# A change to a kernel

A Trainium2 kernel in raw Bass. Each change is traced through the code before it is run; then its result is given, and at the end why.

## The inputs

From the reference program:

~~~python
kernel_name = 'mk_decoder_postln_d2_seqx_r8_577a51'
~~~

The reference program's inputs, by name, type and shape:

~~~text
x: float32 [8, 256, 128]
ctx_1024: float32 [8, 512, 128]
L0_attn_ln_att_g: float32 [128]
L0_attn_ln_att_b: float32 [128]
L0_attn_ln_ffn_g: float32 [128]
L0_attn_ln_ffn_b: float32 [128]
L0_attn_att_time_decay: float32 [128]
L0_attn_att_time_first: float32 [128]
L0_attn_att_mix_k: float32 [128]
L0_attn_att_mix_v: float32 [128]
L0_attn_att_mix_r: float32 [128]
L0_attn_att_wk: float32 [128, 128]
L0_attn_att_wv: float32 [128, 128]
L0_attn_att_wr: float32 [128, 128]
L0_attn_att_wo: float32 [128, 128]
L0_attn_ffn_mix_k: float32 [128]
L0_attn_ffn_mix_r: float32 [128]
L0_attn_ffn_wk: float32 [128, 512]
L0_attn_ffn_wv: float32 [512, 128]
L0_attn_ffn_wr: float32 [128, 128]
L0_xattn_q_w: float32 [128, 128]
L0_xattn_k_w: float32 [128, 128]
L0_xattn_norm_w: float32 [128]
L0_xattn_gate_w: float32 [128, 128]
L0_xattn_gate_b: float32 [128]
L0_ffn_Wr: float32 [8, 128]
L0_ffn_W1: float32 [8, 128, 512]
L0_ffn_b1: float32 [8, 512]
L0_ffn_Wo: float32 [512, 128]
L0_ffn_bo: float32 [128]
L0_ffn_gamma: float32 [128]
L0_ffn_beta: float32 [128]
L1_attn_W_attn: float32 [128, 384]
L1_attn_b_attn: float32 [384]
L1_attn_W_proj: float32 [128, 128]
L1_attn_b_proj: float32 [128]
L1_xattn_Wq: float32 [1024, 128]
L1_xattn_bq: float32 [1024]
L1_xattn_Wk: float32 [1024, 128]
L1_xattn_bk: float32 [1024]
L1_xattn_Wv: float32 [1024, 128]
L1_xattn_bv: float32 [1024]
L1_xattn_Wo: float32 [128, 1024]
L1_ffn_Wr: float32 [128, 8]
L1_ffn_br: float32 [8]
L1_ffn_W1: float32 [8, 128, 512]
L1_ffn_b1: float32 [8, 512]
L1_ffn_W2: float32 [8, 512, 128]
L1_ffn_b2: float32 [8, 128]
~~~

## The kernel

This version passes the check below. Parts that the changes do not touch are left out, as marked.

~~~python
from contextlib import ExitStack
import concourse.bass as bass
from concourse import mybir
F32 = mybir.dt.float32
BF16 = mybir.dt.bfloat16
U32 = mybir.dt.uint32
ALU = mybir.AluOpType
ACT = mybir.ActivationFunctionType
AX = mybir.AxisListType
P = 128
D = 128
BATCH, SEQ, CTX = 8, 256, 512
GROUP = 2
# ... lines 14 to 19 left out
LIN = 512
HT = LIN // P
# ... lines 22 to 35 left out
R_LNG, R_LNB, R_FLNG, R_FLNB, R_DECAY, R_FIRST, R_MK, R_MV, R_MR, R_FMK, R_FMR, R_NORMW = range(12)
# ... lines 37 to 40 left out
R_B2 = R_B1 + E * HT
R_XBV = R_B2 + E
N_COL = R_XBV + PAIRS
V_GATEB, V_BV, V_BO, V_BPROJ, V_GAMMA, V_BETA, V_NORMW = range(7)
V_BR = 7 * D
N_ROW = V_BR + E
# ... lines 47 to 60 left out
):
    with ExitStack() as stack:
        def sb(name, shape, dt=F32):
            return stack.enter_context(nc.sbuf_tensor(name, shape, dt))
# ... lines 65 to 68 left out
        fwv = sb("fwv", [P, HT, D])
        fwr = sb("fwr", [P, D])
        qw, kw, gw_raw = (sb(n, [P, D]) for n in ("qw", "kw", "gw_raw"))
        qk_fold = sb("qk_fold", [P, D])
# ... lines 73 to 78 left out
        wo0 = sb("wo0", [P, HT, D])
# ... lines 80 to 84 left out
        w2b = sb("w2b", [P, E, HT, D])
        col_rows = sb("col_rows", [N_COL, D])
        cols = sb("cols", [P, N_COL])
# ... lines 88 to 95 left out
        xbv_out = sb("xbv_out", [P, D])
# ... lines 97 to 99 left out
        before = sb("before", [P, P], BF16)
# ... lines 101 to 115 left out
        class Carve:
            def __init__(self):
                self.at = 0
            def __call__(self, *shape, parts=P):
                n = 1
                for k in shape:
# ... lines 122 to 125 left out
                if len(shape) == 2:
                    return view.rearrange("p (a b) -> p a b", b=shape[1])
                if len(shape) == 3:
                    return view.rearrange("p (a b c) -> p a b c", b=shape[1], c=shape[2])
                return view
        setup, att_c, sparse_c, cross_c, mix_c = (Carve() for _ in range(5))
# ... lines 132 to 153 left out
        big = sb("big", [P, HT, TOK])
        big2 = sb("big2", [P, HT, TOK])
# ... lines 156 to 177 left out
        SP_ = [sparse_c(2 * QUAD, P) for _ in range(2)]
        spT = [sparse_c(2 * TOK) for _ in range(3)]
# ... lines 180 to 198 left out
        kv_more = sb("kv_more", [P, HT, TOK])
# ... lines 200 to 203 left out
        kv_arena = [(cross_c(CTX), cross_c(CTX), cross_c(CTX), cross_c(CTX)) for _ in range(2)]
        KV_HOMES = {
            0: (as_row(X0), qpT[:, :], as_row(nTok), as_row(alpha)),
            1: tuple(big2[:, i, :] for i in range(HT)),
# ... lines 208 to 210 left out
            4: tuple(big[:, i, :] for i in range(HT)),
            5: kv_arena[1],
            6: tuple(kv_more[:, i, :] for i in range(HT)),
# ... lines 214 to 229 left out
        hid = mix_c(2, HT, GROUP * CAP)
# ... lines 231 to 241 left out
        ps = stack.enter_context(nc.psum_tensor("ps", [P, 8, 512], F32))
        def bank(i):
            return ps[:, i, :]
        def tiles(i):
            return ps[:, i, :].rearrange("p (t d) -> p t d", t=TT)
# ... lines 247 to 257 left out
        wT_ps = semaphore("wT_ps")
        wT_sb = semaphore("wT_sb")
        cols_ready = semaphore("cols_ready")
# ... lines 261 to 272 left out
        kf_ps, kf_relu, kf_ready = semaphore("kf_ps"), semaphore("kf_relu"), semaphore("kf_ready")
# ... lines 274 to 277 left out
        ctxT_ps, ctxT_ready = semaphore("ctxT_ps"), semaphore("ctxT_ready")
# ... lines 279 to 305 left out
        o_ps, context_ready = semaphore("o_ps"), semaphore("context_ready")
        wo_ps, wo_added = semaphore("wo_ps"), semaphore("wo_added")
        r1_ps, e1_arg, e1_exp = semaphore("r1_ps"), semaphore("e1_arg"), semaphore("e1_exp")
        two_hot, pos_ps, disp_ready = semaphore("two_hot"), semaphore("pos_ps"), semaphore("disp_ready")
        comb_ready, combT_ps, combT_ready = semaphore("comb_ready"), semaphore("combT_ps"), semaphore("combT_ready")
        xb_ps, xb_ready = semaphore("xb_ps"), semaphore("xb_ready")
        hid_ps, hid_ready = semaphore("hid_ps"), semaphore("hid_ready")
        y_ps, y_ready = semaphore("y_ps"), semaphore("y_ready")
        ysl_ps, ysl_ready, comb_ps = semaphore("ysl_ps"), semaphore("ysl_ready"), semaphore("comb_ps")
        def one_row(v):
            return v.rearrange("(a n) -> a n", a=1)
        def half(w, n):
            return w.rearrange("(t p) n -> p t n", p=P)
        loads = [
            (qw[:, :], q_w), (kw[:, :], k_w), (gw_raw[:, :], gate_w), (wr0_raw[:, :], m0_wr),
            (xw_raw[:, 0, :, :], half(x1_wq, D)), (xw_raw[:, 1, :, :], half(x1_wk, D)),
            (xw_raw[:, 2, :, :], half(x1_wv, D)),
            (xw_raw[:, 3, :, :], x1_wo.rearrange("p (j f) -> p j f", f=P)),
        ]
        layer_loads = [
            (w1a[:, :, :], m0_w1.rearrange("e c h -> c e h")), (wo0[:, :, :], half(m0_wo, D)),
            (wattn[:, :], a1_w), (wproj[:, :], a1_wp), (wr1[:, :], m1_wr),
            (w1b[:, :, :], m1_w1.rearrange("e c h -> c e h")),
        ] + [(w2b[:, e, :, :], half(m1_w2[e, :, :], D)) for e in range(E)]
        first_rows = []
        for row, v in ((R_LNG, ln_att_g), (R_LNB, ln_att_b), (R_FLNG, ln_ffn_g), (R_FLNB, ln_ffn_b),
                       (R_DECAY, time_decay), (R_FIRST, time_first), (R_MK, mix_k), (R_MV, mix_v),
                       (R_MR, mix_r), (R_FMK, ffn_mix_k), (R_FMR, ffn_mix_r), (R_NORMW, norm_w)):
            first_rows.append((col_rows[row:row + 1, :], one_row(v)))
        N_FIRST = len(first_rows)
        mix_loads = [(wk[:, :], att_wk), (wv[:, :], att_wv), (wr[:, :], att_wr)]
        rec_loads = [
            (col_rows[R_BATT:R_BATT + 2, :], a1_b[0:2 * D].rearrange("(j p) -> j p", p=P)),
            (col_rows[R_BQ:R_BQ + PAIRS, :], x1_bq.rearrange("(j p) -> j p", p=P)),
            (col_rows[R_BK:R_BK + PAIRS, :], x1_bk.rearrange("(j p) -> j p", p=P)),
            (col_rows[R_B1:R_B1 + E * HT, :], m1_b1.rearrange("e (h p) -> (e h) p", p=P)),
            (col_rows[R_B2:R_B2 + E, :], m1_b2),
            (col_rows[R_XBV:R_XBV + PAIRS, :], x1_bv.rearrange("(j p) -> j p", p=P)),
            (wo[:, :], att_wo), (fwk[:, :], ffn_wk), (fwv[:, :, :], half(ffn_wv, D)), (fwr[:, :], ffn_wr),
        ]
        for i, v in enumerate((gate_b, a1_b[2 * D:3 * D], m0_bo, a1_bp, m0_gamma, m0_beta, norm_w)):
            loads.append((rows[0:1, i * D:(i + 1) * D], one_row(v)))
        loads.append((rows[0:1, V_BR:V_BR + E], one_row(m1_br)))
        def col(i):
            return cols[:, i:i + 1]
        weight_turns = [([col_rows[0:N_FIRST, :]], cols[:, 0:N_FIRST]), ([col_rows[:, :]], cols[:, N_FIRST:N_COL])]
        for w in range(4):
            for g in range(0, PAIRS, 4):
                weight_turns.append(([xw_raw[:, w, g + i, :] for i in range(4)], xwT[:, w, g:g + 4, :]))
        weight_turns.append(([gw_raw[:, :]], gwT[:, :]))
        weight_turns.append(([wr0_raw[:, :]], wr0T[:, :]))
        N_TURNS = len(weight_turns)
        broadcast_rows = [(rows[0:1, lo:min(lo + 512, N_ROW)], row_bc[:, lo:min(lo + 512, N_ROW)])
# ... lines 359 to 364 stand in the diff
        out_v = out.rearrange("(i b) (t p) d -> i p (b t) d", b=GROUP, p=P)
        ctx_v = ctx_in.rearrange("(i b) (t p) d -> i p (b t) d", b=GROUP, p=P)
        def at(view, it):
            if isinstance(it, int):
                return view[it, :, :, :]
            return view[bass.ds(it, 1), :, :, :].squeeze(0)
        block = stack.enter_context(nc.Block())
        @block.sync
        def _(sp):
            def load_x(it):
                sp.dma_start(X0[:, :, :], at(x_v, it)).then_inc(x_loaded, 16)
            def load_ctx(it):
                sp.dma_start(ctx[:, :, :], at(ctx_v, it)).then_inc(ctx_loaded, 16)
            def store(it):
                sp.wait_ge(out_ready, it * GROUP + GROUP)
                sp.dma_start(at(out_v, it), Y[:, :, :]).then_inc(out_stored, 16)
            load_x(0)
            for dst, src in mix_loads:
                sp.dma_start(dst, src).then_inc(mix_loaded, 16)
            for dst, src in rec_loads:
                sp.dma_start(dst, src).then_inc(rec_loaded, 16)
            for dst, src in loads:
                sp.dma_start(dst, src).then_inc(weights_loaded, 16)
            load_ctx(0)
            sp.dma_start(b1_rest, m0_b1).then_inc(b1_loaded, 16)
            for dst, src in layer_loads:
                sp.dma_start(dst, src).then_inc(layers_loaded, 16)
            sp.wait_ge(b1_split, 1)
            sp.dma_start(b1_parts[E:2 * E, :], b1_mid[:, :]).then_inc(b1_placed, 16)
            sp.dma_start(b1_parts[2 * E:3 * E, :], b1_low[:, :]).then_inc(b1_placed, 16)
            with sp.Fori(0, ITERS - 1) as it:
                sp.wait_ge(o_ps, it * (PAIRS * GROUP) + GROUP)
                load_x(it + 1)
                sp.wait_ge(o_ps, it * (PAIRS * GROUP) + 4 * GROUP)
                load_ctx(it + 1)
                store(it)
            for seq in range(GROUP):
                r = slice(seq * QT, (seq + 1) * QT)
                sp.wait_ge(out_ready, (ITERS - 1) * GROUP + seq + 1)
                sp.dma_start(at(out_v, ITERS - 1)[:, r, :], Y[:, r, :]).then_inc(out_stored, 16)
            sp.wait_ge(out_stored, 16 * (ITERS + 1) + 1)
        @block.tensor
        def _(pe):
            def keep_awake(b, count):
                for _ in range(count):
                    pe.transpose(ps[:, b, 2 * P:3 * P], ident[:, :], ident[:, :])
            def turn_seq(src, b, seq):
                for t in range(seq * QT, (seq + 1) * QT):
                    last = pe.transpose(ps[:, b, t * P:(t + 1) * P], src[:, t, :], ident[:, :])
                return last
            def turn(src, b):
                for seq in range(GROUP):
                    last = turn_seq(src, b, seq)
                return last
            def turn_x(it, n, between=0):
                for seq in range(GROUP):
                    if seq:
                        keep_awake(6, between)
                    pe.wait_ge(layer_done, it * (LAYERS * GROUP) + (n - 1) * GROUP + seq + 1)
                    turn_seq(X, XT_BANKS[n - 1][seq], seq).then_inc(xT_ps, 1)
            def turned_x_read(it, n, seq=GROUP - 1):
                pe.wait_ge(xT_ready, (it * LAYERS + n - 1) * GROUP + seq + 1)
            def token_major(b, lhs, w):
                for t in range(TT):
                    last = pe.matmul(ps[:, b, t * D:(t + 1) * D], lhs[:, t * P:(t + 1) * P], w, start=True, stop=True)
                return last
            def token_major_seq(b, lhs, w, seq):
                for t in range(seq * QT, (seq + 1) * QT):
                    last = pe.matmul(ps[:, b, t * D:(t + 1) * D], lhs[:, t * P:(t + 1) * P], w, start=True, stop=True)
                return last
# ... lines 435 to 448 stand in the diff
                                         stop=(j == PAIRS - 1))
                else:
                    row = broadcast_rows[i - 1][0]
                    last = pe.matmul(ps[:, b, 0:row.shape[1]], ones[0:1, :], row, start=True, stop=True)
                last.then_inc(wT_ps, 1)
            pe.wait_ge(ident_ready, 1)
            keep_awake(5, 20)
            pe.wait_ge(rows_loaded, 16 * len(first_rows))
            set_up(0)
            def turn_ctx(n, b):
                pe.wait_ge(ctx_loaded, n * 16 + 16)
                for g in range(2):
                    for i in range(4):
                        last = pe.transpose(ps[:, b + g, i * P:(i + 1) * P], ctx[:, 4 * g + i, :], ident[:, :])
                    last.then_inc(ctxT_ps, 1)
            def rec_turn(n, k, b):
                for seq in range(GROUP):
                    pe.wait_ge(xhat_ready, n * (2 * GROUP) + (k - 1) * GROUP + seq + 1)
                    last = turn_seq(NHAT, b, seq)
                last.then_inc(hT_ps, 1)
            def rec_project(n, i, b):
                z, w = ((zk, wk), (zv, wv), (zr, wr))[i]
                if i == 0:
                    pe.wait_ge(mix_ready, n * 3 + 1)
                else:
                    pe.wait_ge(vr_mix_ready, n * 2 + i)
                pe.matmul(bank(b), w[:, :], z[:, :, :], start=True, stop=True).then_inc(kvr_ps, 1)
            def rec_attend(n):
                pe.wait_ge(wkv_ready, n + 1)
                token_major(4, rec[:, :, :].rearrange("p b s -> p (b s)"), wo[:, :]).then_inc(att_ps, 1)
            def rec_widen(n, h):
                if h == 0:
                    pe.wait_ge(mix_ready, n * 3 + 2)
                if h == 3:
                    pe.wait_ge(kf_relu, n * HT + 1)
                pe.matmul(bank((6, 7, 5, 6)[h]), fwk[:, h * P:(h + 1) * P], zk[:, :, :], start=True, stop=True)\
                    .then_inc(kf_ps, 1)
            def rec_gate(n):
                pe.wait_ge(mix_ready, n * 3 + 3)
# ... lines 488 to 496 stand in the diff
            def first_turn(k):
                pe.wait_ge(xhat_ready, 2 * k - 1)
                turn_seq(NHAT, 5, 0).then_inc(half_turned, 1)
                pe.wait_ge(xhat_ready, 2 * k)
                turn_seq(NHAT, 4, 1).then_inc(hT_ps, 1)
            def first_keys(seq):
                if seq == 0:
                    pe.wait_ge(half_ready, 1)
                    pe.wait_ge(mix_ready, 1)
                else:
                    pe.wait_ge(hT_ready, 1)
                o = ps[:, 6 + seq, seq * SEQ:(seq + 1) * SEQ]
                pe.matmul(o, own_w[0], hT[:, seq, 1:SEQ + 1], start=True, stop=False)
                return pe.matmul(o, past_w[0], hT[:, seq, 0:SEQ], start=False, stop=True)
            def first_project(w, b):
                pe.wait_ge(vr_mix_ready, w)
                pe.matmul(bank(b), own_w[w], hT[:, :, 1:SEQ + 1], start=True, stop=False)
                pe.matmul(bank(b), past_w[w], hT[:, :, 0:SEQ], start=False, stop=True).then_inc(kvr_ps, 1)
            def first_recurrent(n):
                first_turn(1)
                first_keys(0).then_inc(half_key_ps, 1)
                first_keys(1).then_inc(kvr_ps, 1)
                first_project(1, 5)
                first_project(2, 4)
                pe.wait_ge(rec_loaded, 16 * len(rec_loads))
                set_up(1)
                pe.wait_ge(kvr_ready, 2)
                keep_awake(5, 26)
# ... lines 525 to 541 stand in the diff
                rec_narrow(n, 0)
                rec_narrow(n, 1)
                project_v(5, 3, 1)
                pe.wait_ge(consts_ready, 1)
            def memory(it):
                project_k(6, 1, 0)
                pe.wait_ge(rf_ready, it + 1)
                project_v(6, 7, 0)
                turn_x(it, 1)
                project_k(6, 5, 1)
                pe.wait_ge(xw_ready, it + 1)
                pe.matmul(bank(3), qk_fold[:, :], OT[:, :], start=True, stop=True).then_inc(qp_ps, 1)
                keys_read(it, 6, 0)
                for seq in range(GROUP):
                    pe.wait_ge(nhat_ready, it * GROUP + seq + 1)
                    last = turn_seq(NHAT, 1, seq)
                last.then_inc(nT_ps, 1)
                pe.wait_ge(qp_ready, it + 1)
                def context_logits(t):
                    b, base = t // QT, 2 * (t % 2)
                    pe.matmul(bank(base), qpT[:, t * P:(t + 1) * P], ctxT[:, b * CTX:(b + 1) * CTX], start=True, stop=True)
                def own_logits(t):
                    b, tq, base = t // QT, t % QT, 2 * (t % 2)
                    nk = (tq + 1) * P
                    q = qpT[:, t * P:(t + 1) * P]
                    k0 = b * SEQ + nk - P
                    if tq:
                        pe.matmul(ps[:, base + 1, 0:nk - P], q, nT[:, b * SEQ:k0], start=True, stop=True)
                    pe.matmul(ps[:, base + 1, nk - P:nk], ident_bf[:, :], causal[:, :], start=True, stop=False)
                    pe.matmul(ps[:, base + 1, nk - P:nk], q, nT[:, k0:k0 + P], start=False, stop=True)\
                        .then_inc(lg_ps, 1)
                def turn_probs(t):
                    pe.wait_ge(lg_exp, it * TT + t + 1)
                    if t == 0:
                        keys_read(it, 6, 1)
                    lo = 0 if t == TT - 1 else 4 * 512
                    for k in range(KT + t % QT + 1):
                        last = pe.transpose(psf[:, lo + k * P:lo + (k + 1) * P],
                                            prob[:, t % 2, k * P:(k + 1) * P], ident[:, :])
                    last.then_inc(pT_ps, 1)
                def values(t):
                    b, tq = t // QT, t % QT
                    if t == 0:
                        values_read(it, 6, 1)
                        pe.wait_ge(ntok_ready, it + 1)
                    if t == QT:
                        pe.wait_ge(gate_sum, it + 1)
                    if t < TT - 1:
                        pe.wait_ge(pT_ready, it * (TT - 1) + t + 1)
                    else:
                        pe.wait_ge(pT_last, it + 1)
                    n = KT + tq + 1
                    for k in range(n):
                        v = ctx[:, b * KT + k, :] if k < KT else nTok[:, b * QT + k - KT, :]
# ... lines 596 to 618 left out
                project_k(7, 2, 0)
                project_k(7, 3, 1)
                project_v(7, 4, 0)
                project_v(7, 5, 1)
                project_k(0, 1, 0)
            def mixture_top1(it):
                turn_x(it, 2)
                keys_read(it, 7, 0)
                project_k(0, 2, 1)
# ... lines 628 to 638 left out
                project_k(2, 7, 0)
# ... lines 640 to 649 left out
                project_k(3, 4, 0)
# ... lines 651 to 654 left out
                for e in range(E):
# ... lines 656 to 658 left out
                    for h in range(HT):
# ... lines 660 to 664 left out
                    if 0 <= h < HT:
# ... lines 666 to 670 left out
                pe.wait_ge(inter_ready, it * HT + HT)
                for t in range(TT):
                    o = ps[:, 1 + t // QT, t * D:(t + 1) * D]
                    for h in range(HT):
                        last = pe.matmul(o, big[:, h, t * P:(t + 1) * P], wo0[:, h, :], start=(h == 0), stop=(h == HT - 1))
                    if t % QT == QT - 1:
                        last.then_inc(moe_ps, 1)
                project_k(1, 3, 0)
                project_k(1, 4, 1)
                project_v(1, 5, 0)
                project_v(1, 6, 1)
                project_k(4, 7, 0)
                keys_read(it, 1, 0)
                project_k(4, 3, 1)
# ... lines 685 to 690 left out
            def project_k(j, b, seq):
                pe.matmul(bank(b), xwT[:, 1, j, :], ctxT[:, seq * CTX:(seq + 1) * CTX], start=True, stop=True)\
                    .then_inc(k_ps, 1)
# ... lines 694 to 703 left out
            def sparse_attention(it):
# ... lines 705 to 801 left out
                keep_awake(5, 5)
# ... lines 803 to 826 left out
                project_k(2, 4, 1)
                project_k(3, 5, 1)
                project_v(2, 7, 0)
            def cross_attention(it, more_groups=True):
# ... lines 831 to 859 left out
                def values(j, seq):
                    if seq:
                        pe.wait_ge(context_ready, it * (PAIRS * GROUP) + j * GROUP + 1)
                    elif j:
# ... lines 864 to 921 left out
                for j in range(PAIRS):
                    for t in range(TT):
# ... lines 924 to 927 left out
                        elif j + 1 < PAIRS:
# ... lines 929 to 933 left out
                keep_awake(6, 34)
            def mixture_top2(it, more=True):
                turn_x(it, 5, between=4)
                keep_awake(6, 3)
# ... lines 938 to 943 left out
                if more:
                    turn_ctx(it + 1, 5)
                    keep_awake(4, 4)
                    for seq in range(GROUP):
                        pe.wait_ge(ctxT_ready, (it + 1) * 2 + seq + 1)
                        project_k(5, 3 + seq, seq)
                else:
                    keep_awake(6, 32)
# ... lines 952 to 962 left out
                else:
                    keep_awake(6, 18)
# ... lines 965 to 983 left out
                def up(e):
                    for h in range(HT):
# ... lines 986 to 988 left out
                def down(e):
# ... lines 990 to 992 left out
                    for h in range(HT):
                        last = pe.matmul(ps[:, 2 + e % 2, 0:W], w2b[:, e, h, :], hid[:, e % 2, h, :],
                                         start=(h == 0), stop=(h == HT - 1))
# ... lines 996 to 998 left out
                up(0)
                for e in range(E):
                    if e + 1 < E:
                        up(e + 1)
                    if more and e == 0:
                        rec_attend(it + 1)
                    down(e)
                    if e == 0:
                        turn_comb()
                    if more and e == 1:
                        pe.wait_ge(combT_ready, it + 1)
                        rec_turn(it + 1, 2, 5)
                    if more and 3 <= e < 3 + HT // 2:
                        rec_widen(it + 1, 2 * (e - 3))
                        rec_widen(it + 1, 2 * (e - 3) + 1)
                    if more and e == 5:
                        rec_gate(it + 1)
                    if more and e == 6:
                        rec_narrow(it + 1, 0)
                if more:
                    rec_narrow(it + 1, 1)
                else:
                    keep_awake(0, 3)
                pe.wait_ge(y_ready, it * E + E)
                for b in range(GROUP):
                    for k in range(SB):
                        n = min(P, SLOTS - k * P)
                        last = pe.transpose(ps[0:n, b, k * D:(k + 1) * D], yT[:, b, k * P:k * P + n], ident[:, :])
                    last.then_inc(ysl_ps, 1)
                pe.wait_ge(combT_ready, it + 1)
                for t in range(TT):
                    b, chunks = t // QT, list(range(SB))
                    if t % QT == 0:
                        pe.wait_ge(ysl_ready, it * GROUP + b + 1)
                    else:
                        chunks.reverse()
                    for k in chunks:
                        n = min(P, SLOTS - k * P)
                        last = pe.matmul(ps[:, 4 - b, t * D:(t + 1) * D], combT[0:n, k, t * P:(t + 1) * P],
                                         ySl[0:n, b, k, :], start=(k == chunks[0]), stop=(k == chunks[-1]))
                    if t % QT == QT - 1:
                        last.then_inc(comb_ps, 1)
            def group(it, more=True):
                memory(it)
                mixture_top1(it)
                sparse_attention(it)
                cross_attention(it, more)
                mixture_top2(it, more)
            first_recurrent(0)
            for it in range(ITERS):
                group(it, more=it < ITERS - 1)
        @block.scalar
        def _(act):
            def copy(dst, src):
# ... lines 1053 to 1065 stand in the diff
            set_up(0)
            act.wait_ge(wT_sb, 1)
            act.activation(decay_e[:, :], col(R_DECAY), ACT.Exp).then_inc(cols_ready, 1)
            def x_turned(it, n):
                for seq in range(GROUP):
                    act.wait_ge(xT_ps, (it * LAYERS + n - 1) * GROUP + seq + 1)
                    r = slice(seq * SEQ, (seq + 1) * SEQ)
                    copy(XT[:, r], ps[:, XT_BANKS[n - 1][seq], r]).then_inc(xT_ready, 1)
            def ctx_turned(n, b):
                for g in range(2):
                    act.wait_ge(ctxT_ps, n * 2 + g + 1)
                    copy(ctxT[:, g * 512:(g + 1) * 512], bank(b + g)).then_inc(ctxT_ready, 1)
            def rec_turned(n, k, b, scale, shift):
                act.wait_ge(hT_ps, n * 2 + k)
                act.activation(hT[:, :, 1:SEQ + 1], seqs(b), ACT.Identity, bias=col(shift), scale=col(scale))\
                    .then_inc(hT_ready, 1)
            def rec_projected(n, i, b):
                act.wait_ge(kvr_ps, n * 3 + i + 1)
                copy((kS, vS)[i][:, :, :], seqs(b)).then_inc(kvr_ready, 1)
            def rec_exp(n, i):
                act.wait_ge(wkv_arg, n * 4 + i + 1)
                if i in (0, 3):
                    shift = decay_w[:, 0:1] if i == 0 else col(R_FIRST)
                    act.activation(ex[i][:, :, :], ex[i][:, :, :], ACT.Exp, bias=shift).then_inc(wkv_exp, 1)
                else:
                    act.activation(ex[i][:, :, :], ex[i][:, :, :], ACT.Exp).then_inc(wkv_exp, 1)
            def rec_receptance(n, b):
                act.wait_ge(kvr_ps, n * 3 + 3)
                act.activation(rS[:, :, :], seqs(b), ACT.Sigmoid).then_inc(kvr_ready, 1)
            def rec_rectify(n, h):
                act.wait_ge(kf_ps, n * HT + h + 1)
                act.activation(big[:, h, :], bank((6, 7, 5, 6)[h]), ACT.Relu).then_inc(kf_relu, 1)
            def rec_gated(n):
                act.wait_ge(rf_ps, n + 1)
                act.activation(rf[:, :, :], tiles(7), ACT.Sigmoid).then_inc(rf_ready, 1)
            def first_turned(k, scale, shift):
                for seq, turned, done in ((0, half_turned, half_ready), (1, hT_ps, hT_ready)):
                    act.wait_ge(turned, k)
                    act.activation(hT[:, seq, 1:SEQ + 1], ps[:, 5 - seq, seq * SEQ:(seq + 1) * SEQ], ACT.Identity,
                                   bias=col(shift), scale=col(scale)).then_inc(done, 1)
            def first_key(seq):
                return copy(kS[:, seq, :], ps[:, 6 + seq, seq * SEQ:(seq + 1) * SEQ])
            def first_recurrent(n):
                first_turned(1, R_LNG, R_LNB)
                act.wait_ge(half_key_ps, 1)
                first_key(0).then_inc(half_key_ready, 1)
                act.wait_ge(kvr_ps, 1)
                first_key(1).then_inc(kvr_ready, 1)
                rec_exp(n, 0)
                rec_exp(n, 1)
                rec_projected(n, 1, 5)
# ... lines 1117 to 1131 stand in the diff
                rec_gated(n)
                context_values(n, 5, 3, 1)
            def keys(it, j, b, seq):
                act.wait_ge(k_ps, it * (2 * PAIRS) + K_ORDER.index((j, seq)) + 1)
                act.activation(keys_of(j, seq), bank(b), ACT.Identity, bias=col(R_BK + j)).then_inc(k_ready, 1)
            def context_values(it, j, b, seq):
                act.wait_ge(vx_ps, it * (2 * PAIRS) + V_ORDER.index((j, seq)) + 1)
                copy(values_of(j, seq), tiles(b)).then_inc(vx_ready, 1)
            def memory(it):
                act.activation(decay_e[:, :], col(R_DECAY), ACT.Exp)
                for seq in range(GROUP):
                    act.wait_ge(layer_done, it * (LAYERS * GROUP) + seq + 1)
                    for t in range(seq * QT, (seq + 1) * QT):
                        last = act.activation(alpha[:, t, :], X[:, t, :], ACT.Square, scale=float(D) ** -0.5,
                                              accum_out=ssq[:, t:t + 1])
                    last.then_inc(ssq_ready, 1)
                act.wait_ge(xT_ps, it * (LAYERS * GROUP) + GROUP)
                act.activation(OT[:, :], bank(0), ACT.Identity, scale=col(R_NORMW)).then_inc(xw_ready, 1)
                keys(it, 6, 1, 0)
                copy(XT[:, :], bank(0)).then_inc(xT_ready, GROUP)
                act.wait_ge(qp_ps, it + 1)
                copy(qpT[:, :], bank(3)).then_inc(qp_ready, 1)
                act.wait_ge(nT_ps, it + 1)
                act.activation(nT[:, :], bank(1), ACT.Identity, scale=col(R_NORMW)).then_inc(nT_ready, 1)
                keys(it, 6, 5, 1)
                context_values(it, 6, 7, 0)
                def exps(t):
                    n = CTX + (t % QT + 1) * P
                    act.wait_ge(lg_max, it * TT + t + 1)
                    lo = 2 * (t % 2) * 512
                    act.activation(prob[:, t % 2, 0:n], psf[:, lo:lo + n], ACT.Exp, bias=nmax[:, t:t + 1],
                                   scale=lg_scale[:, t:t + 1], accum_out=rsum[:, 0, t:t + 1]).then_inc(lg_exp, 1)
                exps(0)
                context_values(it, 6, 6, 1)
                exps(1)
                for t in range(TT - 1):
                    n = CTX + (t % QT + 1) * P
                    act.wait_ge(pT_ps, it * TT + t + 1)
                    copy(probT[:, 0, 0:n], psf[:, 4 * 512:4 * 512 + n]).then_inc(pT_ready, 1)
                    if t + 2 < TT:
                        exps(t + 2)
                    if t == QT:
                        act.wait_ge(gate_sum, it + 1)
                        act.activation(alpha[:, :, :], alpha[:, :, :], ACT.Sigmoid).then_inc(alpha_ready, 1)
                keys(it, 7, 2, 0)
                keys(it, 7, 3, 1)
                context_values(it, 7, 4, 0)
                context_values(it, 7, 5, 1)
                keys(it, 0, 1, 0)
            def mixture_top1(it):
                x_turned(it, 2)
                keys(it, 0, 2, 1)
                context_values(it, 0, 5, 0)
                context_values(it, 0, 6, 1)
# ... lines 1186 to 1189 left out
                for h, b in enumerate((5, 6, 7, 0)):
                    act.wait_ge(pre_ps, it * HT + h + 1)
# ... lines 1192 to 1300 left out
            def mixture_top2(it, more=True):
# ... lines 1302 to 1322 left out
                def relu(e):
                    act.wait_ge(hid_ps, it * E + e + 1)
                    for h in range(HT):
                        last = act.activation(hid[:, e % 2, h, :], ps[:, e % 2, h * W:(h + 1) * W], ACT.Relu,
                                              bias=col(R_B1 + e * HT + h))
                    last.then_inc(hid_ready, 1)
                relu(0)
                for e in range(E):
# ... lines 1331 to 1338 left out
                    if more and e == 1:
                        rec_turned(it + 1, 2, 5, R_FLNG, R_FLNB)
                    if more and 3 <= e < 3 + HT // 2:
# ... lines 1342 to 1362 left out
        def _(pool):
# ... lines 1364 to 1383 left out
            def masks():
# ... lines 1385 to 1389 left out
                for dst, src in ((ident_bf, ident), (causal, causal_f), (before, before_f), (iota_e, iota_ei),
                                 (iota_c, iota_ci)):
                    pool.tensor_copy(dst[:, :], src[:, :])
                pool.drain()
            def expert_rows():
                select(pick_f[:, :, :], ALU.not_equal, 1.0, 0, [[-1, E], [0, P]], 1)
                pool.drain()
                pool.tensor_copy(pick[:, :, :], pick_f[:, :, :]).then_inc(consts_ready, 1)
# ... lines 1398 to 1481 left out
                if it == 0:
                    pool.wait_ge(onehot_ready, 1)
                    split_biases()
                rstd_of(it, 2)
                rstd_of(it, 3)
                def keys_of_tile(n):
                    t = SP_ORDER[n]
                    pool.tensor_tensor(km[n % 2].rearrange("p (i k) -> p i k", i=QUAD),
                                       kT[:, t * P:(t + 1) * P].unsqueeze(1).to_broadcast([P, QUAD, P]),
                                       quad_mask[:, :].unsqueeze(2).to_broadcast([P, QUAD, P]), ALU.mult)\
                        .then_inc(km_ready, 1)
                pool.wait_ge(km_first, it + 1)
                for b in range(GROUP):
                    k0 = b * SEQ + P - CB
                    last = pool.tensor_tensor(far_keys[:, b, :].rearrange("p (h c) -> p h c", c=CB),
                                              kT[:, k0:k0 + CB].unsqueeze(1).to_broadcast([P, NH, CB]),
                                              head_mask[:, :].unsqueeze(2).to_broadcast([P, NH, CB]), ALU.mult)
                last.then_inc(far_keys_ready, 1)
                keys_of_tile(1)
                pool.wait_ge(v_ready, it + 1)
                by_head = "p t (h d) -> p t h d"
                for i in range(QUAD):
                    last = pool.tensor_tensor(VQ[i].rearrange(by_head, h=NH), V[:, :, :].rearrange(by_head, h=NH),
                                              quad_heads[:, i:i + 1, :].unsqueeze(3).to_broadcast([P, TT, NH, HD]),
                                              ALU.mult)
                last.then_inc(vq_ready, 1)
                pool.wait_ge(s_ps, it * UNITS + 2)
                keys_of_tile(2)
                pool.tensor_tensor(NHAT[:, :, :], X[:, :, :], bproj_bc[:, :].unsqueeze(1).to_broadcast([P, TT, D]),
                                   ALU.add).then_inc(base_ready, 1)
                pool.wait_ge(s_ps, it * UNITS + 4)
                keys_of_tile(3)
                rstd_of(it, 4)
                if more:
                    rec_rstd(it + 1, 1)
                    rec_token_change(it + 1)
                    rec_value_mix()
                    rec_key_differences(it + 1)
                    rec_weighted_values(it + 1)
                    rec_own_differences(it + 1)
                    rec_own_values(it + 1)
                    rec_numerator(it + 1)
                rstd_of(it, 5)
                if more:
                    rec_numerator_gated(it + 1)
                    rec_rstd(it + 1, 2)
                if more:
                    rec_rstd(it + 1, 3)
                else:
                    rstd_of(it, 6)
            rec_rstd(0, 1)
            masks()
            pool.wait_ge(den_ready, 1)
# ... lines 1535 to 1542 stand in the diff
                group(it, more=it < ITERS - 1)
        @block.vector
        def _(dve):
            def tiles_of(seq):
                return range(seq * QT, (seq + 1) * QT)
            def half_of(view, seq):
                return view[:, seq * QT:(seq + 1) * QT, :]
            def moments(src, seq):
                for t in tiles_of(seq):
                    dve.bn_stats(bn[:, t, 0:6], src[:, t, :])
                dve.drain()
                for t in tiles_of(seq):
                    last = dve.bn_aggr(mv[:, t, :], bn[:, t, :])
                return last
            def normalised(src, dst, seq):
                for t in tiles_of(seq):
                    last = dve.tensor_scalar(dst[:, t, :], src[:, t, :], mv[:, t, 0:1], rstd[:, t:t + 1],
                                             ALU.subtract, ALU.mult)
                return last
            def layer_norm(it, n, prepare, src, dst, done):
                for seq in range(GROUP):
                    prepare(seq)
                    moments(src, seq).then_inc(var_ready, 1)
                for seq in range(GROUP):
                    dve.wait_ge(rstd_ready, it * (LNS * GROUP) + (n - 1) * GROUP + seq + 1)
                    normalised(src, dst, seq).then_inc(done, 1)
            def rec_normalised(n, k, src, dst, done, last_use=None):
                for seq in range(GROUP):
                    if last_use is not None:
                        last_use(seq)
                    dve.wait_ge(rrstd_ready, n * (RNS * GROUP) + (k - 1) * GROUP + seq + 1)
                    normalised(src, dst, seq).then_inc(done, 1)
            def token_change():
                dve.tensor_tensor(dT[:, :, :], hT[:, :, 1:SEQ + 1], hT[:, :, 0:SEQ], ALU.subtract)
                dve.drain()
            def token_shift(z, r, done):
                for b in range(GROUP):
                    last = dve.scalar_tensor_tensor(out=z[:, b, :], in0=dT[:, b, :], scalar=col(r),
                                                    in1=hT[:, b, 0:SEQ], op0=ALU.mult, op1=ALU.add)
                last.then_inc(done, 1)
            dve.memset(hT[:, :, 0:1], 0.0).then_inc(out_stored, 1)
            dve.memset(bn[:, :, 6:8], 0.0)
            dve.memset(bn_eps, 1e-5 * D)
            dve.memset(o_max[:, :, 0:1], -1e38)
            dve.memset(p_num[:, :, 0:1], 0.0)
            dve.memset(q_den[:, :, 0:1], 0.0)
            dve.memset(w_bc[:, :], 0.0)
            def rec_first_moments(n):
                dve.wait_ge(x_loaded, n * 16 + 16)
                for seq in range(GROUP):
                    moments(X0, seq).then_inc(rvar_ready, 1)
            def rec_first_normalised(n):
                rec_normalised(n, 1, X0, NHAT, xhat_ready)
            def rec_key_mix(n):
# ... lines 1597 to 1631 left out
            def rec_second_norm(n):
                dve.wait_ge(att_ps, n + 1)
                for seq in range(GROUP):
                    dve.tensor_tensor(half_of(X1, seq), half_of(X0, seq), half_of(tiles(4), seq), ALU.add)
# ... lines 1636 to 1643 left out
            def rec_feed(n, last_use_of_x=None):
                for h in range(HT):
                    dve.wait_ge(kf_relu, n * HT + h + 1)
                    dve.tensor_tensor(big2[:, h, :], big[:, h, :], big[:, h, :], ALU.mult).then_inc(kf_ready, 1)
                dve.tensor_tensor(X1[:, :, :], X1[:, :, :], X0[:, :, :], ALU.add)
                dve.wait_ge(rf_ready, n + 1)
                for seq in range(GROUP):
                    dve.wait_ge(ffn_ps, n * GROUP + seq + 1)
                    h = half_of(rf, seq)
                    dve.tensor_tensor(h, h, half_of(tiles(5 + seq), seq), ALU.mult)
# ... lines 1654 to 1674 left out
            def other_columns():
                dve.wait_ge(wT_sb, 2)
# ... lines 1677 to 1707 left out
            def memory(it):
# ... lines 1709 to 1718 left out
                for t in range(TT):
# ... lines 1720 to 1725 left out
                    if t == 1:
                        dve.wait_ge(gate_ps, it + 1)
                        dve.tensor_tensor(alpha[:, :, :], tiles(7), gate_bc[:, :].unsqueeze(1).to_broadcast([P, TT, D]),
# ... lines 1729 to 1751 left out
            def mixture_top1(it):
# ... lines 1753 to 1775 left out
                for seq in range(GROUP):
                    dve.wait_ge(moe_ps, it * GROUP + seq + 1)
                    dve.tensor_tensor(half_of(Y, seq), half_of(NHAT, seq), half_of(tiles(1 + seq), seq), ALU.add)
# ... lines 1779 to 1793 left out
            def sparse_attention(it):
# ... lines 1795 to 1821 left out
                def add_attention(seq):
                    dve.wait_ge(proj_ps, it * GROUP + seq + 1)
                    dve.tensor_tensor(half_of(Y, seq), half_of(NHAT, seq), half_of(tiles(1 + seq), seq), ALU.add)
# ... lines 1825 to 1841 left out
                dve.tensor_tensor(V[:, :, :], tiles(7), bv_bc[:, :].unsqueeze(1).to_broadcast([P, TT, D]), ALU.add)
# ... lines 1843 to 1864 left out
            def cross_attention(it, more_groups=True):
# ... lines 1866 to 1883 left out
                def row_max_ahead(j, t, h):
                    if t + 2 < TT:
                        row_max(j, 2 * (t + 2) + h)
                    elif j + 1 < PAIRS:
# ... lines 1888 to 1925 left out
                dve.tensor_tensor(X1[:, :, :], X[:, :, :], xbv_out[:, :].unsqueeze(1).to_broadcast([P, TT, D]), ALU.add)
# ... lines 1927 to 1941 left out
            def mixture_top2(it, more=True):
# ... lines 1943 to 1988 left out
                def add_mixture(seq):
                    dve.wait_ge(comb_ps, it * GROUP + seq + 1)
                    dve.tensor_tensor(half_of(Y, seq), half_of(X, seq), half_of(tiles(4 - seq), seq), ALU.add)
# ... lines 1992 to 2030 left out
def kernel(**inputs):
# ... lines 2032 to 2037 left out
    for name in _INS:
        a = _np.ascontiguousarray(inputs[name])
        arrays[f"in_{name}_dram"] = a
        args.append(nc.dram_tensor(f"in_{name}_dram", a.shape, _mybir.dt.from_np(a.dtype), kind="ExternalInput").ap())
# ... lines 2042 to 2045 left out
~~~

## The check

Each version is built for the chip and then run in the instruction-level simulator with its race detector on. The run must end, and the outputs must be finite and agree with the reference within bounds. A version can fail by a data race, a semaphore race, a deadlock, NaN or inf, wrong values, a read of memory that it has not written, or a refusal by the build. The simulator fills memory that was never written with NaN and refuses most reads of bytes that still belong to an earlier tile.

## Change 1, to the kernel above

~~~diff
--- before.py
+++ after.py
@@ -359,6 +359,9 @@
                           for lo in range(0, N_ROW, 512)]
         own_w, past_w = ([kv_more[:, i, w * D:(w + 1) * D] for w in range(3)] for i in range(2))
         N_SETUP = N_TURNS + 2 + len(broadcast_rows)
+        first_row = N_TURNS + 1
+        SETUP_ORDER = [*range(0, 5), first_row, *range(5, 8), *range(first_row + 1, N_SETUP - 1),
+                       *range(8, N_TURNS + 1), N_SETUP - 1]
         SETUP_BANKS = 4
         XT_BANKS = ((0, 0), (0, 7), (0, 2), (0, 2), (0, 2))
         x_v = x.rearrange("(i b) (t p) d -> i p (b t) d", b=GROUP, p=P)
@@ -435,14 +438,15 @@
             def set_up(n):
                 if n >= SETUP_BANKS:
                     pe.wait_ge(wT_sb, n - SETUP_BANKS + 1)
-                b, i = n % SETUP_BANKS, n - N_TURNS
-                if n < N_TURNS:
-                    for g, src in enumerate(weight_turns[n][0]):
+                b, step = n % SETUP_BANKS, SETUP_ORDER[n]
+                i = step - N_TURNS
+                if step < N_TURNS:
+                    for g, src in enumerate(weight_turns[step][0]):
                         k = src.shape[0]
                         last = pe.transpose(ps[:, b, g * P:g * P + k], src, ident[0:k, 0:k])
                 elif i == 0:
                     last = pe.matmul(ps[:, b, 0:D], qw[:, :], kw[:, :], start=True, stop=True)
-                elif n == N_SETUP - 1:
+                elif step == N_SETUP - 1:
                     pe.wait_ge(cols_ready, 4)
                     for j in range(PAIRS):
                         last = pe.matmul(ps[:, b, 0:D], xbv_wide[:, j, :], xwT[:, 3, j, :], start=(j == 0),
@@ -488,9 +492,11 @@
                 pe.wait_ge(kf_relu, n * HT + 2)
                 token_major(7, zr[:, :, :].rearrange("p b s -> p (b s)"), fwr[:, :]).then_inc(rf_ps, 1)
             def rec_narrow(n, seq):
-                pe.wait_ge(kf_ready, n * HT + HT)
+                pe.wait_ge(kf_ready, n * HT + HT - 1)
                 for t in range(seq * QT, (seq + 1) * QT):
                     for h in range(HT):
+                        if seq == 0 and t == 0 and h == HT - 1:
+                            pe.wait_ge(kf_ready, n * HT + HT)
                         last = pe.matmul(ps[:, 5 + seq, t * D:(t + 1) * D], big2[:, h, t * P:(t + 1) * P],
                                          fwv[:, h, :], start=(h == 0), stop=(h == HT - 1))
                 last.then_inc(ffn_ps, 1)
@@ -525,17 +531,16 @@
                 pe.wait_ge(weights_loaded, 16 * len(loads))
                 for i in range(2, N_SETUP - 1):
                     set_up(i)
-                keep_awake(5, 14)
                 rec_attend(n)
                 set_up(N_SETUP - 1)
                 pe.wait_ge(wT_sb, N_SETUP)
                 turn_ctx(n, 2)
-                for seq in range(GROUP):
-                    pe.wait_ge(ctxT_ready, n * 2 + seq + 1)
-                    project_k(5, seq, seq)
+                pe.wait_ge(ctxT_ready, n * 2 + 1)
+                project_k(5, 0, 0)
                 first_turn(2)
+                pe.wait_ge(ctxT_ready, n * 2 + 2)
+                project_k(5, 1, 1)
                 project_v(5, 2, 0)
-                keep_awake(3, 8)
                 for h in range(HT):
                     rec_widen(n, h)
                 rec_gate(n)
@@ -1053,13 +1058,13 @@
                 return act.activation(dst, src, ACT.Copy)
             def set_up(n):
                 act.wait_ge(wT_ps, n + 1)
-                b = n % SETUP_BANKS
-                if n >= N_TURNS:
-                    dst = ([qk_fold[:, :]] + [d for _, d in broadcast_rows] + [xbv_out[:, :]])[n - N_TURNS]
+                b, step = n % SETUP_BANKS, SETUP_ORDER[n]
+                if step >= N_TURNS:
+                    dst = ([qk_fold[:, :]] + [d for _, d in broadcast_rows] + [xbv_out[:, :]])[step - N_TURNS]
                     src = ps[:, b, 0:dst.shape[1]]
                 else:
-                    srcs, dst = weight_turns[n]
-                    src = tiles(b) if len(srcs) == 4 else ps[:, b, (N_FIRST if n == 1 else 0):srcs[0].shape[0]]
+                    srcs, dst = weight_turns[step]
+                    src = tiles(b) if len(srcs) == 4 else ps[:, b, (N_FIRST if step == 1 else 0):srcs[0].shape[0]]
                 copy(dst, src).then_inc(wT_sb, 1)
             for dst, src in first_rows:
                 act.dma_start(dst, src).then_inc(rows_loaded, 16)
@@ -1117,15 +1122,15 @@
                 rec_exp(n, 2)
                 rec_exp(n, 3)
                 rec_receptance(n, 4)
-                for i in range(1, N_TURNS + 1):
-                    set_up(i)
+                set_up(1)
+                act.wait_ge(wT_sb, 2)
                 copy(xbv_wide, cols[:, R_XBV:R_XBV + PAIRS].unsqueeze(2).to_broadcast([P, PAIRS, P])).then_inc(cols_ready, 1)
-                for i in range(N_TURNS + 1, N_SETUP):
+                for i in range(2, N_SETUP):
                     set_up(i)
                 ctx_turned(n, 2)
+                first_turned(2, R_FLNG, R_FLNB)
                 for seq in range(GROUP):
                     keys(n, 5, seq, seq)
-                first_turned(2, R_FLNG, R_FLNB)
                 context_values(n, 5, 2, 0)
                 for h in range(HT):
                     rec_rectify(n, h)
@@ -1535,8 +1540,8 @@
             rec_numerator(0)
             rec_numerator_gated(0)
             head_constants()
+            expert_rows()
             rec_rstd(0, 2)
-            expert_rows()
             pool.wait_ge(wT_sb, N_SETUP)
             rec_rstd(0, 3)
             for it in range(ITERS):
~~~

### Trace

1. Hunks in order.
   - Tables: adds `first_row` and `SETUP_ORDER`, the step performed at each set-up position.
   - PE `set_up`: bank and waits go by position `n`, operands by `step`.
   - `rec_narrow`: first wait drops to `kf_ready` HT-1, with a second wait at HT; banks 5 and 6, `big2`.
   - PE `first_recurrent`: removes `keep_awake(5, 14)` and `keep_awake(3, 8)`; `project_k(5, 1, 1)` moves behind `first_turn(2)`; banks 0 to 5.
   - ACT `set_up`: same remapping into `qk_fold`, `row_bc`, `xbv_out`, `xwT`, `gwT`, `wr0T` and `cols`.
   - ACT `first_recurrent`: the `xbv_wide` copy moves to just after position 1, with a new wait; `first_turned(2)` moves ahead of `keys`.
   - Pool: `expert_rows()` moves ahead of `rec_rstd(0, 2)`.

2. Is `SETUP_ORDER` a permutation of the right length? Pair indices 0 to 7 appear in the `project_k` calls, and the turn loop steps by 4, so PAIRS is 8. `weight_turns` has 2 + 4*2 + 2 = 12 entries. `N_ROW` is 896 + E, so there are two broadcast pieces and `N_SETUP` is 16. `first_row` is 13. The list is 0,1,2,3,4,13,5,6,7,14,8,9,10,11,12,15. That is sixteen entries, each step once.

3. Do PE and ACT agree on each position?
   - n=1 is step 1 on both sides, and ACT takes columns from `N_FIRST` by `step == 1`.
   - n=5 is step 13, i=1. PE uses `broadcast_rows[0]`; ACT's list index 1 is that piece's destination.
   - n=9 is step 14, i=2: `broadcast_rows[1]` against list index 2.
   - n=14 is step 12, i=0: `qk_fold` on both.
   - n=15 is step 15, i=3: `xbv_out`, the last entry.
   - Four-source steps 2 to 9 still read `tiles(b)`, and the 512-wide row output fills one bank exactly.

   The operands match.

4. Do banks recycle safely? Position 5 uses bank 1 and PE waits `wT_sb` 2, so position 1 has been copied out. Position 15 uses bank 3 and waits 12, so position 11 is out. ACT alone increments `wT_sb` in the printed code, one per position in order. The rule depends on n, not on the step, so the permutation leaves it intact.

5. Are the sources ready at the earlier positions? Position 5 reads `rows`, loaded under `weights_loaded`, and `pe.wait_ge(weights_loaded, 16 * len(loads))` stands before position 2. It also reads `ones`, whose writer is in omitted lines. PE has already taken `ident_ready`, `kvr_ready` 2 and `rec_loaded` there. The only waits between positions 5 and 13 were on ACT's set-up copies, and ACT's printed sequence there has no wait other than `wT_ps`. Moving the row earlier therefore drops no edge to a DVE or Pool writer.

6. The last set-up reads `xwT[:, 3, j, :]` for j=0..7, made by steps 8 and 9. Formerly `cols_ready` 4 included an ACT increment issued after all turns, which covered them. That increment now comes after position 1 only. What covers steps 8 and 9? They sit at positions 10 and 11. PE executes `pe.wait_ge(wT_sb, n - SETUP_BANKS + 1)` with n=15, value 12, so positions 0 to 11 are complete. Step 9 is exactly the twelfth copy. The cover is tight, with no spare position, but sufficient.

7. `xbv_wide` reads `cols[:, R_XBV:...]`, written by the immediately preceding ACT copy. Can it be stale? The added `act.wait_ge(wT_sb, 2)` waits for that copy's completion. The Vector and Scalar read-after-write warning in the Trainium skill's VectorE page is met by this wait. Could ACT wait on itself for ever? PE's position 1 precedes `wT_sb`-dependent work and needs only `rec_loaded`, so no. PE's reader at position 15 still waits `cols_ready` 4. The storage behind `xbv_wide` is declared in omitted lines; an overlay on raw weights cannot be judged.

8. Does the earlier increment let some `cols_ready` wait be met by a different producer? The DVE side, `other_columns`, begins at `wT_sb` 2. In the old order ACT's increment followed copies waiting only on `wT_ps`, and PE's positions 2 to 12 waited only on ACT. DVE's wait for `wT_sb` 2 did not by itself order its increments with it. The printed wait is for 4. Other waits are not printed.

9. `rec_narrow`, n=0. Seq 0, t=0: h=0,1,2 follow `kf_ready` 3, and DVE increments once per h in order, so `big2[:, 0..2]` exist. Before h=3 it waits 4. t=1 and seq 1 come later on PE, so they inherit 4. For n=1 the values are 7 and 8, by the same arithmetic.
   Is bank 5 free at `kf_ready` 3? Its rectifier reader is h=2 in `(6, 7, 5, 6)`, and `kf_relu` 3 precedes `kf_ready` 3. Bank 6 is still read for h=3, but PE writes it only in seq 1, after 4. Holding a wait inside an open accumulation group changes no written bits in bank 5, since no other matmul intervenes.

10. PE order in the first group. `project_k(5, 0, 0)` reads `ctxT[:, 0:512]`, produced by the first `ctx_turned` copy, under `ctxT_ready` 1. `project_k(5, 1, 1)` follows `ctxT_ready` 2. Order (5,0), (5,1) is the same on both engines, so `k_ps` indices stay in step. `project_v(5, 2, 0)` overwrites bank 2, whose ACT reader is the g=0 copy, finished under `ctxT_ready` 2. Banks 0 and 1 are free through the `wT_sb` 16 wait.

11. Can ACT's new order deadlock? ACT finishes `ctx_turned`, then waits `half_turned` 2 and `hT_ps` 2. PE reaches `first_turn(2)` needing only `ctxT_ready` 1 and `xhat_ready` 3, 4. Those come from DVE and Pool's `rec_rstd(0, 2)`, upstream of ACT's keys. PE then does both keys projections without waiting for ACT's copies. No cycle appears.

12. Does ACT overwrite `hT` too soon? PE's readers in `first_project` precede `first_turn(2)`, and the Trainium skill's TensorE page states matmuls complete in program order. DVE's and Pool's uses are unaffected by the keys, since those waits reached only PE work. Bank 4's reader `rec_second_norm` is still upstream of `xhat_ready`.

13. Who frees bank 1 for `project_k(6, 1, 0)` in `memory`? ACT's keys still precede `rec_rectify`, and PE has `kf_ready` 4, hence `kf_relu` 4, from later on ACT's FIFO queue. The same chain covers banks 0 and 2. Widening h=2 into bank 5 follows `mix_ready` 2, downstream of `hT_ready`. Removed `keep_awake` calls carry no wait or increment, and no reader uses what they wrote.

14. Pool: `expert_rows` has its drain between select and copy, and printed lines show no wait in it. `rec_rstd(0, 2)` merely starts later. PE's `consts_ready` 1 wait is later still. Whether `pick_f` shares bytes with recurrence scratch is in omitted lines, and nothing printed shows that it does.

15. Weighing: no printed access loses its order. The riskiest new access is position 15's read of `xwT[:, 3, 4..7, :]`, closed by the `wT_sb` 12 wait with step 9 at position 11. Remaining doubt lies in unseen overlays of `xbv_wide` and `pick_f` and unseen `wT_sb` or `cols_ready` thresholds. The forecast is a pass.

Verdict before the run: it passes the check (chance of passing: 86 in 100).

### Result

The version passed the check. It also gave the right result on a Trainium2 chip.

## Why change 1 passed

A near version failed with a data race:

~~~text
RaceCondition: Single-core race (core 0)
READ(cols) without proper synchronization with prior op WRITE(cols) which is Activation instruction #25, but this READ is only synchronized with Activation instructions through #18.
Prior Instruction I-8002 : ACT Activation wait:S[wT_ps]>=2 out=[dt.float32@cols_set+12:[[78, 128], [1, 66]]] in=[dt.float32@ps_set+524:[[4096, 128], [1, 66]], 0, 1, 0] func=ActivationFunctionType.Copy  update:S[wT_sb]++1
Current Instruction I-8003 : ACT Activation out=[dt.float32@arena_set+7304:[[10240, 128], [1, 1024]]] in=[dt.float32@cols_set+70:[[78, 128], [1, 8], [0, 128]], 0, 1, 0] func=ActivationFunctionType.Copy  update:S[cols_ready]++1
~~~

From that version to this one:

~~~diff
--- before.py
+++ after.py
@@ -1124,4 +1124,5 @@
                 rec_receptance(n, 4)
                 set_up(1)
+                act.wait_ge(wT_sb, 2)
                 copy(xbv_wide, cols[:, R_XBV:R_XBV + PAIRS].unsqueeze(2).to_broadcast([P, PAIRS, P])).then_inc(cols_ready, 1)
                 for i in range(2, N_SETUP):
~~~

The easiest break is the moved `xbv_wide` copy. It reads `cols` from column 70, bytes that `set_up(1)` writes on ACT one instruction earlier (columns 12 to 77).

In the kernel before the change the copy came after position 12. ACT had waited for `wT_ps` 13, and PE had waited for `wT_sb` 9 before that turn, so the write of `cols` was already ordered through PE. Moved next to `set_up(1)`, the read loses that chain. `act.wait_ge(wT_sb, 2)` restores it, because `wT_sb` reaches 2 only when position 1's copy completes.

The near version lacks just that line. Its message names the pair: I-8002 writes `cols_set+12`, 66 wide, and I-8003 reads `cols_set+70`, synchronized only through Activation #18 while the write is #25. The rule comes from the message, and the VectorE page agrees: queue order does not make a same-engine read-after-write safe.

The move also takes the ACT `cols_ready` increment away from the turns of `xwT[:, 3, ...]`. Those are now at positions 10 and 11, and position 15 waits for `wT_sb` 12, which covers both.

The trace in hindsight. The forecast was right. Step 7 decided it: it asked whether the `cols` read could be stale and closed that with `act.wait_ge(wT_sb, 2)`, the line whose absence raced. Step 6 closed the other tight place; recounted, steps 8 and 9 stand at positions 10 and 11, and 15 - 4 + 1 = 12.

One sentence of step 11 is false: PE does not do both keys projections after `first_turn(2)` without waiting for ACT's copies. `project_k(5, 0, 0)` stands before that turn, behind `ctxT_ready` 1, and `project_k(5, 1, 1)` stands after it, behind `ctxT_ready` 2. Both waits are met by `ctx_turned`, which ACT issues before `first_turned(2)`, so the finding of no cycle holds.

Steps 5 (writer of `ones`), 7 (storage of `xbv_wide`), 8 (unseen waits) and 14 (storage of `pick_f`) rested partly on left-out lines. The message shows `xbv_wide` in a shared arena, so that doubt was real. The clean run under the race detector settles these doubts for the checker, and the chip run gave the right result.

To carry over. When a copy on ACT is moved up next to the ACT instruction that writes its source, check which round trip through another engine used to order the two, and that a wait on the writer's own completion semaphore or an explicit drain replaces it.
